# A change to a kernel

A Trainium2 kernel in raw Bass. Each change is traced through the code before it is run; then its result is given, and at the end why.

## The inputs

From the reference program:

~~~python
kernel_name = 'mk_adj_resnorm_d2_adj_r2_90fb25'
~~~

The reference program's inputs, by name, type and shape:

~~~text
x: float32 [64, 128, 128]
adj: float32 [128, 128]
L0_gnn_Wg0: float32 [128, 128]
L0_gnn_bg0: float32 [128]
L0_gnn_Wg1: float32 [128, 128]
L0_gnn_bg1: float32 [128]
L0_gnn_Wih: float32 [4, 512, 128]
L0_gnn_Whh: float32 [4, 512, 128]
L0_gnn_bih: float32 [4, 512]
L0_gnn_bhh: float32 [4, 512]
L1_gnn_W: float32 [128, 384]
~~~

## The kernel

This version passes the check below. Parts that the changes do not touch are left out, as marked.

~~~python
from contextlib import ExitStack
import concourse.bass as bass
from concourse import mybir
ALU = mybir.AluOpType
ACT = mybir.ActivationFunctionType
AX_X = mybir.AxisListType.X
F32 = mybir.dt.float32
F32R = mybir.dt.float32r
BF16 = mybir.dt.bfloat16
BATCH, STEPS, DIM = 64, 128, 128
P = 128
GB = 4
GROUPS = BATCH // GB
HEADS = 4
HEAD_DIM = DIM // HEADS
MAX_SKIP = 4
# ... lines 17 to 21 left out
WINDOWS = {p: STEPS // p for p in range(2, MAX_SKIP + 1)}
# ... lines 23 to 25 left out
def gates_of(step):
    return (GATE_I, GATE_G, GATE_O) if step == 0 else (GATE_F, GATE_I, GATE_G, GATE_O)
class Job:
    def __init__(self, p, pair, step, side, number, gates, later, turn, gates_of_last, distance, unsplit, unsplit_then, final):
        self.p, self.pair, self.step, self.side = p, pair, step, side
# ... lines 31 to 34 left out
        self.before = number - (distance - 1 + unsplit_then)
LAST_PAIR = {p: PAIRS[p] - 1 for p in PAIRS}
START = {2: (2, 6, 0)}
for _p in range(3, MAX_SKIP + 1):
# ... lines 39 to 44 left out
def body_jobs(p, pair):
    last = isinstance(pair, int) and pair == LAST_PAIR[p]
    final = last and p == MAX_SKIP
    after = (p + 1, 0) if last else (p, pair + 1)
    order = [(p, pair, step, side) for step in range(1, p - 1) for side in range(2)]
    order.append((p, pair, p - 1, 0))
    if not final:
        order.append((*after, 0, 0))
    order.append((p, pair, p - 1, 1))
    if not final:
        order.append((*after, 0, 1))
    place = {(0, 0): -3, (0, 1): -1}
    if p == 2 and isinstance(pair, int) and pair == 0:
# ... lines 58 to 62 left out
    for n, (p_, pair_, step, side) in enumerate(order):
        distance = n - place[step - 1, side] if step > 0 else 1
        jobs.append(Job(p_, pair_, step, side, pair * (2 * p) + (jobs0 + n), pair * (8 * (p - 1) + 6) + (gates0 + gates),
                        pair * (2 * (p - 1)) + (later0 + later), n % 2, gates_of_last, distance,
                        unsplit, unsplit_at.get((step - 1, side), 0), final))
        if step > 0:
            place[step, side], unsplit_at[step, side] = n, unsplit
            later += 1
        if p_ == MAX_SKIP and step == p_ - 1:
            unsplit += 1
        gates_of_last = len(gates_of(step))
        gates += gates_of_last
    return jobs
def reach(engine, semaphore, count):
    if not isinstance(count, int) or count > 0:
        engine.wait_ge(semaphore, count)
def build(nc, x, adj, Wg0, bg0, Wg1, bg1, Wih, Whh, bih, bhh, Wqkv, out):
    x_groups = x.rearrange("(g b) t d -> g t b d", b=GB)
    out_groups = out.rearrange("(g b) t d -> g t b d", b=GB)
    with ExitStack() as ctx:
        def sem(name):
            return ctx.enter_context(nc.semaphore(name))
        def sb(stack, name, shape, dtype=F32):
            return stack.enter_context(nc.sbuf_tensor(name, shape, dtype))
        bank = ctx.enter_context(nc.psum_tensor("bank", [P, 8, 512], F32))
        ident = sb(ctx, "ident", [P, P])
        ident_bf = sb(ctx, "ident_bf", [P, P], BF16)
        mask = sb(ctx, "mask", [P, 1, P], BF16)
# ... lines 91 to 110 stand in the diff
        rstd1 = [sb(ctx, f"rstd1{q}", [P, GB]) for q in range(2)]
# ... lines 112 to 121 stand in the diff
        adj_nat = sb(gcn_mem, "adj_nat", [P, P])
        adjT = sb(gcn_mem, "adjT", [P, P])
        wg0 = sb(gcn_mem, "wg0", [P, DIM])
        wg1 = sb(gcn_mem, "wg1", [P, DIM])
        bg0_rows = sb(gcn_mem, "bg0_rows", [P, DIM])
        bg1_rows = sb(gcn_mem, "bg1_rows", [P, DIM])
        bias0 = sb(gcn_mem, "bias0", [P, 1, DIM])
        bias1 = sb(gcn_mem, "bias1", [P, 1, P])
        raw = state[:].rearrange("k t b -> k (t b)")[:, 0:2 * MAX_SKIP * 4 * P].rearrange(
            "k (w p q r) -> k w p q r", w=2, p=MAX_SKIP, q=4)
        wih_raw, whh_raw = raw[:, 0], raw[:, 1]
        b_raw = sb(gcn_mem, "b_raw", [4 * MAX_SKIP, 2, P])
        b_sum = sb(gcn_mem, "b_sum", [4 * MAX_SKIP, P])
        ax = [sb(gcn_mem, f"ax{q}", [P, GB * STEPS]) for q in range(2)]
        pre0 = [sb(gcn_mem, f"pre0{q}", [P, GB, DIM]) for q in range(2)]
        h0 = [sb(gcn_mem, f"h0{q}", [P, GB, DIM]) for q in range(2)]
        ah = [sb(gcn_mem, f"ah{q}", [P, GB * STEPS]) for q in range(2)]
        pre1 = [sb(gcn_mem, f"pre1{q}", [P, GB * STEPS]) for q in range(2)]
        h1_hi = [sb(gcn_mem, f"h1_hi{q}", [P, GB * STEPS], F32R) for q in range(2)]
        h1_lo = [sb(gcn_mem, f"h1_lo{q}", [P, GB * STEPS], F32R) for q in range(2)]
        gcn_mem.close()
        step_mem = ExitStack()
# ... lines 144 to 146 left out
        cell = [sb(step_mem, f"cell{q}", [P, N]) for q in range(2)]
        cell_tanh = [sb(step_mem, f"cell_tanh{q}", [P, N]) for q in range(2)]
        hid = [sb(step_mem, f"hid{q}", [P, N]) for q in range(2)]
        hid_hi = [sb(step_mem, f"hid_hi{q}", [P, N], F32R) for q in range(2)]
        hid_lo = [sb(step_mem, f"hid_lo{q}", [P, N], F32R) for q in range(2)]
        step_mem.close()
        lstm_mem.close()
        attn_mem = ExitStack()
# ... lines 155 to 162 stand in the diff
        oT = [sb(attn_mem, f"oT{q}", [P, GB * STEPS]) for q in range(2)]
        z = [sb(attn_mem, f"z{q}", [P, GB, DIM]) for q in range(2)]
        res = [sb(attn_mem, f"res{q}", [P, GB, DIM]) for q in range(2)]
        neg_max = [sb(attn_mem, f"neg_max{q}", [P, HEADS]) for q in range(2)]
        den = [sb(attn_mem, f"den{q}", [P, GB * HEADS]) for q in range(2)]
        rden = [sb(attn_mem, f"rden{q}", [P, GB * HEADS, 1]) for q in range(2)]
        stats2 = [sb(attn_mem, f"stats2{q}", [P, GB, 6]) for q in range(2)]
        mv2 = [sb(attn_mem, f"mv2{q}", [P, GB, 2]) for q in range(2)]
        var2 = [sb(attn_mem, f"var2{q}", [P, GB]) for q in range(2)]
        rstd2 = [sb(attn_mem, f"rstd2{q}", [P, GB]) for q in range(2)]
        half_made, var1_done, var2_done = sem("half_made"), sem("var1_done"), sem("var2_done")
        adj_in, gcn_weights_in, lstm_weights_in = sem("adj_in"), sem("gcn_weights_in"), sem("lstm_weights_in")
        qkv_weights_in = sem("qkv_weights_in")
        x_in = [sem(f"x_in{q}") for q in range(2)]
        zeroed, ident_made, ident_bf_made = sem("zeroed"), sem("ident_made"), sem("ident_bf_made")
        prep_pe, adjT_done, prep_dve = sem("prep_pe"), sem("adjT_done"), sem("prep_dve")
        mask_made = sem("mask_made")
        ax_mm, ax_copied, xw_mm, pre0_done, h0_done = (sem(s) for s in ("ax_mm", "ax_copied", "xw_mm", "pre0_done", "h0_done"))
        ah_mm, ah_copied, hw_mm, pre1_done, hi1_done, lo1_done = (
            sem(s) for s in ("ah_mm", "ah_copied", "hw_mm", "pre1_done", "hi1_done", "lo1_done"))
        wT_mm, w_hi_done, w_lo_done = sem("wT_mm"), sem("w_hi_done"), sem("w_lo_done")
        bias_sum, bias_mm, bias_done = sem("bias_sum"), sem("bias_mm"), sem("bias_done")
        gate1_mm, gate1_done, cell1_done, tanh1_done, hid1_done, hid1_hi_done, pass1_done = (
            sem(s) for s in ("gate1_mm", "gate1_done", "cell1_done", "tanh1_done", "hid1_done", "hid1_hi_done", "pass1_done"))
        gate_mm, gate_done = sem("gate_mm"), sem("gate_done")
        in_cell_done, kept_done = sem("in_cell_done"), sem("kept_done")
        cell_done, tanh_done, hid_done, hid_hi_done, job_done = (
# ... lines 190 to 197 stand in the diff
            sem(s) for s in ("oT_done", "o_mm", "rden_done", "scaled_done", "z_done", "bn2_done", "mv2_done", "rstd2_done", "res_done"))
        stored = [sem(f"stored{q}") for q in range(2)]
        s_mm, max_done, exp_done, pT_mm, pT_done, pv_mm = (
            sem(s) for s in ("s_mm", "max_done", "exp_done", "pT_mm", "pT_done", "pv_mm"))
        QUADS = 2 * MAX_SKIP - 1
        quads = [(wih_raw, wih_hi, wih_lo, p) for p in range(MAX_SKIP)] + \
                [(whh_raw, whh_hi, whh_lo, p) for p in range(MAX_SKIP - 1)]
        def columns(buffer, p):
            return buffer[:, 0:WINDOWS[p] * CHUNK[p]].rearrange("k (w b) -> k w b", b=CHUNK[p])
        def window(buffer, j):
            n, p = CHUNK[j.p], j.p
            part = buffer[:, 0:WINDOWS[p] * p, :].rearrange("k (w s) b -> k w s b", s=p)
            return part[:, :, j.step, bass.ds(j.pair * (2 * n) + j.side * n, n)]
        HG_BANK, Q_BANK, K_BANK, O_BANK = 0, 1, 2, 3
        S_BANK, PT_BANK = (4, 5), (6, 7)
        AX_BANK, XW_BANK, AH_BANK, HW_BANK, GATE1_BANK, W_BANK = 0, 1, 2, 3, (4, 5, 6), (7, 4, 5, 6)
        def graph_schedule(engine, body):
            for g in range(4):
                body(g, g % 2)
            with engine.Fori(0, (GROUPS - 4) // 2) as i:
                for side in range(2):
                    body(i * 2 + (4 + side), side)
            for g in range(GROUPS, GROUPS + 4):
                body(g, g % 2)
# ... lines 222 to 228 stand in the diff
            for p in range(2, MAX_SKIP + 1):
                start = 1 if p == 2 else 0
                if start:
                    for j in body_jobs(p, 0):
                        job(j)
                if LAST_PAIR[p] - start > 1:
                    with engine.Fori(start, LAST_PAIR[p]) as pair:
                        for j in body_jobs(p, pair):
# ... lines 237 to 240 left out
                if p == MAX_SKIP:
                    between(-1)
                for n, j in enumerate(body_jobs(p, LAST_PAIR[p])):
                    job(j)
                    if p == MAX_SKIP:
                        between(n)
        def attention_schedule(engine, body, first):
            for g in range(first, 4):
                body(g, g % 2)
            with engine.Fori(0, (GROUPS - 6) // 2) as i:
                for side in range(2):
                    body(i * 2 + (4 + side), side)
            for g in range(GROUPS - 2, GROUPS + 2):
                body(g, g % 2)
        def exists(g):
            return not isinstance(g, int) or 0 <= g < GROUPS
        block = ctx.enter_context(nc.Block())
        @block.sync
        def _(sp):
            sp.dma_start(adj_nat[:], adj).then_inc(adj_in, 16)
            def load_x(g, q):
                reach(sp, ax_mm, g - 1)
                sp.dma_start(xr[q][:], x_groups[g]).then_inc(x_in[q], 16)
            load_x(0, 0)
            sp.dma_start(bg0_rows[:], bg0.partition_broadcast(P)).then_inc(gcn_weights_in, 16)
            sp.dma_start(bg1_rows[:], bg1.partition_broadcast(P)).then_inc(gcn_weights_in, 16)
            load_x(1, 1)
            with sp.Fori(0, GROUPS // 2 - 1) as i:
                for q in range(2):
                    load_x(i * 2 + (2 + q), q)
            def piece_loads(g, q):
                if exists(g + 2):
                    if isinstance(g, int) and g < 0:
                        sp.wait_ge(ax_mm, GROUPS)
                    reach(sp, y_done, g + 1)
                    sp.dma_start(xr[q][:], x_groups[g + 2]).then_inc(x_in[q], 16)
            def piece_keys(g, q):
                if exists(g + 1):
# ... lines 279 to 289 stand in the diff
                    sp.dma_start(out_groups[g - 2], res[q][:]).then_inc(stored[q], 16)
            def body(g, q):
                piece_loads(g, q)
                piece_keys(g, q)
                piece_store(g, q)
            attention_schedule(sp, body, -2)
            for q in range(2):
                sp.wait_ge(stored[q], 16 * GROUPS // 2)
        @block.gpsimd
        def _(pool):
            pool.memset(ident[:], 0.0).then_inc(zeroed, 1)
# ... lines 301 to 311 stand in the diff
                c = columns(cell[j.side], j.p)
                pool.wait_ge(gate_done, j.gates + 1)
                pool.tensor_tensor(c, columns(gate[j.turn][GATE_F], j.p), c, ALU.mult).then_inc(kept_done, 1)
            def gather_state(g, q):
                if not exists(g):
                    return
                reach(pool, hgT_mm, g - 1)
# ... lines 319 to 333 left out
            def between(n):
                if n == -1:
                    pool.wait_ge(hid_done, START[MAX_SKIP][0] + 2 * (MAX_SKIP - 2) + 1)
# ... lines 337 to 352 left out
        def _(pe):
# ... lines 354 to 361 left out
            def product(out_bank, hi, lo, x_hi, x_lo, first, last):
                pe.matmul(out_bank, lo, x_hi, start=first, stop=False)
                pe.matmul(out_bank, hi, x_lo, start=False, stop=False)
                return pe.matmul(out_bank, hi, x_hi, start=False, stop=last)
            def adj_x(g, q):
# ... lines 367 to 369 left out
                reach(pe, ax_copied, g)
                for b in range(GB):
                    mm = pe.matmul(bank[:, AX_BANK, b * P:(b + 1) * P], xr[q][:, b, :], adjT[:], start=True, stop=True)
                mm.then_inc(ax_mm, 1)
            def adj_h(g, q):
# ... lines 375 to 377 left out
                reach(pe, ah_copied, g)
                for b in range(GB):
                    mm = pe.matmul(bank[:, AH_BANK, b * P:(b + 1) * P], h0[q][:, b, :], adjT[:], start=True, stop=True)
                mm.then_inc(ah_mm, 1)
            def times_wg0(g, q):
# ... lines 383 to 385 left out
                reach(pe, pre0_done, g)
                for b in range(GB):
                    mm = pe.matmul(bank[:, XW_BANK, b * P:(b + 1) * P], ax[q][:, b * P:(b + 1) * P], wg0[:], start=True, stop=True)
                mm.then_inc(xw_mm, 1)
            def times_wg1(g, q):
# ... lines 391 to 393 left out
                reach(pe, pre1_done, g)
                pe.matmul(bank[:, HW_BANK, :], wg1[:], ah[q][:], start=True, stop=True).then_inc(hw_mm, 1)
            def pass1_gates(g, q):
                if not exists(g):
                    return
                if isinstance(g, int) and g == 0:
                    pe.wait_ge(w_lo_done, QUADS)
                    pe.wait_ge(bias_done, 1)
# ... lines 402 to 408 stand in the diff
                    raw, p = quads[n][0], quads[n][3]
                    if n == 0:
                        pe.wait_ge(lstm_weights_in, 16 * 4)
                        pe.wait_ge(bias_sum, 1)
                        pe.transpose(bank[:, W_BANK[0], 0:4 * MAX_SKIP], b_sum[:],
                                     ident[0:4 * MAX_SKIP, 0:4 * MAX_SKIP]).then_inc(bias_mm, 1)
                        pe.wait_ge(bias_done, 1)
                    reach(pe, w_lo_done, n - 3)
                    for k in QUARTERS:
                        mm = pe.transpose(bank[:, W_BANK[n % 4], k * P:(k + 1) * P], raw[:, p, k, :], ident[:])
                    mm.then_inc(wT_mm, 1)
# ... lines 420 to 428 left out
            def job(j):
                p = j.p
                whole = isinstance(j.number, int)
                if whole and j.number == 0:
                    pe.wait_ge(pass1_done, 4)
                    pe.wait_ge(pre1_done, GROUPS)
                if whole and j.number == 1:
                    pe.wait_ge(gate1_done, 3 * GROUPS)
                if whole and j.number == 3:
                    pe.wait_ge(pass1_done, GROUPS)
                if j.final and j.step == 1 and j.side == 0:
                    pe.wait_ge(gate_done, j.gates)
                if not (whole and j.number < 2) and not j.final:
                    pe.wait_ge(gate_done, j.gates - j.gates_of_last)
                x_hi, x_lo = (window(s, j) for s in (state_hi, state_lo))
                gates = gates_of(j.step)
                outs = {k: columns(bank[:, (4 if j.final else j.turn * 4) + k, :], p) for k in gates}
# ... lines 446 to 459 stand in the diff
                    return
                pe.wait_ge(hg_done, g + 1)
                reach(pe, x1T_done, g)
                for b in range(GB):
                    mm = pe.transpose(bank[:, HG_BANK, b * P:(b + 1) * P], hg[q][:, b, :], ident[:])
                mm.then_inc(hgT_mm, 1)
            def piece_x1T(g, q):
# ... lines 467 to 469 left out
                for b in range(GB):
                    mm = pe.transpose(bank[:, HG_BANK, b * P:(b + 1) * P], x1[q][:, b, :], ident[:])
                mm.then_inc(x1T_mm, 1)
            def piece_qk(g, q):
                if not exists(g):
                    return
                if isinstance(g, int) and g == 0:
                    pe.wait_ge(qkv_weights_in, 16)
                pe.wait_ge(x1T_done, g + 1)
                reach(pe, scaled_done, g - 2)
                pe.matmul(bank[:, K_BANK, :], wqkv[:, DIM:2 * DIM], x1T[q][:], start=True, stop=True).then_inc(k_mm, 1)
                reach(pe, v_done, g)
                pe.matmul(bank[:, Q_BANK, :], wqkv[:, 0:DIM], x1T[q][:], start=True, stop=True).then_inc(q_mm, 1)
# ... lines 483 to 489 stand in the diff
                mm.then_inc(v_mm, 1)
            def piece_o(g, q):
# ... lines 492 to 498 stand in the diff
            def scores(g, q, b):
                if not exists(g):
                    return
                n = g * GB + b
                if b == 0:
                    pe.wait_ge(k_in[q], g * 32 + (64 - 32 * q))
                reach(pe, exp_done, n - 1)
                if isinstance(g, int) and g == 0 and b == 0:
                    pe.wait_ge(gate_done, ALL_GATES)
# ... lines 508 to 515 stand in the diff
                n = g * GB + b
                pe.wait_ge(exp_done, n + 1)
                reach(pe, pT_done, n - 1)
                for h in range(HEADS):
                    mm = pe.transpose(bank[:, PT_BANK[b % 2], h * P:(h + 1) * P], probs[b % 2][:, h, :], ident[:])
                mm.then_inc(pT_mm, 1)
            def values(g, q, b):
                if not exists(g):
# ... lines 524 to 526 left out
                if b == 0:
                    pe.wait_ge(v_done, g + 1)
                    reach(pe, oT_done, g)
                for h in range(HEADS):
                    rows = slice(h * HEAD_DIM, (h + 1) * HEAD_DIM)
                    mm = pe.matmul(bank[rows, O_BANK, b * P:(b + 1) * P], v[q][:, b, rows], probsT[b % 2][:, h, :],
                                   start=True, stop=True)
                mm.then_inc(pv_mm, 1)
            def between(n):
# ... lines 536 to 539 left out
                if n == 3:
                    piece_hgT(1, 1)
                    piece_qk(0, 0)
                if n == 4:
                    piece_v(0, 0)
            lstm_schedule(pe, job, between)
            def body(g, q):
                r = (q + 1) % 2
                scores(g, q, 0)
                piece_x1T(g + 1, r)
# ... lines 550 to 558 stand in the diff
                piece_v(g + 1, r)
                values(g - 1, r, 3)
                scores(g, q, 3)
                turn_probs(g, 1)
                piece_o(g - 1, r)
                values(g, q, 0)
            attention_schedule(pe, body, 0)
        @block.scalar
        def _(act):
# ... lines 568 to 573 left out
            act.dma_start(whh_raw[:, 0:MAX_SKIP - 1], Whh[1:MAX_SKIP].rearrange("p (q r) k -> r p q k", r=P)).then_inc(
# ... lines 575 to 577 left out
            act.copy(ident_bf[:], ident[:]).then_inc(ident_bf_made, 1)
            def copy_ax(g, q):
# ... lines 580 to 582 left out
                reach(act, xw_mm, g - 1)
                act.copy(ax[q][:], bank[:, AX_BANK, :]).then_inc(ax_copied, 1)
            def relu0(g, q):
# ... lines 586 to 588 left out
                reach(act, ah_mm, g - 1)
                act.activation(h0[q][:], pre0[q][:], ACT.Relu).then_inc(h0_done, 1)
            def copy_ah(g, q):
# ... lines 592 to 594 left out
                reach(act, hw_mm, g - 1)
                act.copy(ah[q][:], bank[:, AH_BANK, :]).then_inc(ah_copied, 1)
            def relu1(g, q):
# ... lines 598 to 600 left out
                reach(act, gate1_mm, (g - 1) * 3)
                act.activation(h1_hi[q][:], pre1[q][:], ACT.Relu).then_inc(hi1_done, 1)
            def pass1_gates(g, q):
                if not exists(g):
                    return
                for n, k in enumerate(gates_of(0)):
                    act.wait_ge(gate1_mm, g * 3 + (n + 1))
                    act.activation(gate1[q][n][:], bank[:, GATE1_BANK[n], :], GATE_FUNCTION[k],
                                   bias=gate_bias[:, k:k + 1]).then_inc(gate1_done, 1)
            def pass1_tanh(g, q):
                if not exists(g):
                    return
                act.wait_ge(cell1_done, g + 1)
                act.activation(cell1_tanh[q][:], cell1[q][:], ACT.Tanh).then_inc(tanh1_done, 1)
            def split_weights(g):
                for n in weight_quads(g):
                    hi, p = quads[n][1], quads[n][3]
                    if n == 0:
                        act.wait_ge(bias_mm, 1)
# ... lines 620 to 626 stand in the diff
                copy_ax(g, q)
                split_weights(g)
                pass1_gates(g - 3, r)
                copy_ah(g - 1, r)
                pass1_tanh(g - 3, r)
                relu0(g, q)
            graph_schedule(act, graph_body)
            def job(j):
                p = j.p
                if not (isinstance(j.number, int) and j.number < 2):
                    act.wait_ge(hid_done, j.number - 1)
                for n, k in enumerate(gates_of(j.step)):
                    act.wait_ge(gate_mm, j.gates + (n + 1))
                    act.activation(columns(gate[j.turn][k], p), columns(bank[:, (4 if j.final else j.turn * 4) + k, :], p), GATE_FUNCTION[k],
                                   bias=gate_bias[:, 4 * (p - 1) + k:4 * (p - 1) + k + 1]).then_inc(gate_done, 1)
                act.wait_ge(cell_done, j.number + 1)
                act.activation(columns(cell_tanh[j.turn], p), columns(cell[j.side], p), ACT.Tanh).then_inc(tanh_done, 1)
            def copy_x1T(g, q):
                if not exists(g):
                    return
# ... lines 647 to 664 stand in the diff
                n = g * GB + b
                act.wait_ge(max_done, n + 1)
                reach(act, pT_mm, n - 1)
                if b == 0:
                    reach(act, rden_done, g - 1)
                for h in range(HEADS):
                    e = act.activation(probs[b % 2][:, h, :], bank[:, S_BANK[b % 2], h * P:(h + 1) * P], ACT.Exp,
                                       bias=neg_max[b % 2][:, h:h + 1], accum_out=den[q][:, b * HEADS + h:b * HEADS + h + 1])
                e.then_inc(exp_done, 1)
            def copy_pT(g, b):
                if not exists(g):
                    return
                n = g * GB + b
                act.wait_ge(pT_mm, n + 1)
                reach(act, pv_mm, n - 1)
                act.copy(probsT[b % 2][:], bank[:, PT_BANK[b % 2], :].rearrange("j (h i) -> j h i", h=HEADS)).then_inc(pT_done, 1)
            def between(n):
# ... lines 682 to 702 stand in the diff
        def _(dve):
            dve.wait_ge(adj_in, 16)
            dve.tensor_scalar(mask[:, 0, :], adj_nat[:], 0.0, MASKED, ALU.is_equal, ALU.mult).then_inc(mask_made, 1)
            dve.wait_ge(prep_pe, 1)
            dve.tensor_copy(adjT[:], bank[:, 0, 0:P]).then_inc(adjT_done, 1)
            dve.wait_ge(prep_pe, 3)
            dve.tensor_copy(bias0[:, 0, :], bank[:, 1, 0:P]).then_inc(prep_dve, 1)
            dve.tensor_copy(bias1[:, 0, :], bank[:, 3, 0:P]).then_inc(prep_dve, 1)
# ... lines 711 to 713 left out
            def add0(g, q):
# ... lines 715 to 717 left out
                reach(dve, h0_done, g - 1)
                dve.tensor_tensor(pre0[q][:], bank[:, XW_BANK, :].rearrange("t (b d) -> t b d", b=GB),
                                  bias0[:].to_broadcast([P, GB, DIM]), ALU.add).then_inc(pre0_done, 1)
            def add1(g, q):
# ... lines 722 to 724 left out
                reach(dve, lo1_done, g - 1)
                dve.tensor_tensor(pre1[q][:].rearrange("k (b t) -> k b t", b=GB),
                                  bank[:, HW_BANK, :].rearrange("k (b t) -> k b t", b=GB),
                                  bias1[:].to_broadcast([P, GB, STEPS]), ALU.add).then_inc(pre1_done, 1)
            def low1(g, q):
# ... lines 730 to 732 left out
                dve.scalar_tensor_tensor(out=h1_lo[q][:], in0=pre1[q][:], scalar=0.0, in1=h1_hi[q][:].bitcast(F32),
                                         op0=ALU.max, op1=ALU.subtract).then_inc(lo1_done, 1)
            def pass1_cell(g, q):
# ... lines 736 to 738 left out
                dve.tensor_tensor(cell1[q][:], gate1[q][0][:], gate1[q][1][:], ALU.mult).then_inc(cell1_done, 1)
            def group_states(buffer, g):
                return buffer[:, :, bass.ds(g * GB, GB)].rearrange("k t b -> k b t")
            def pass1_hidden(g, q):
# ... lines 743 to 746 left out
                dve.tensor_tensor(group_states(state, g), gate1[q][2][:].rearrange("k (b t) -> k b t", b=GB),
                                  cell1_tanh[q][:].rearrange("k (b t) -> k b t", b=GB), ALU.mult).then_inc(hid1_done, 1)
# ... lines 749 to 752 left out
                dve.tensor_copy(group_states(state_hi, g), group_states(state, g)).then_inc(hid1_hi_done, 1)
            def pass1_lo(g, q):
                if not exists(g):
                    return
                dve.wait_ge(hid1_hi_done, g + 1)
                dve.tensor_tensor(group_states(state_lo, g), group_states(state, g), group_states(state_hi, g).bitcast(F32),
                                  ALU.subtract).then_inc(pass1_done, 1)
            def split_weights(g):
# ... lines 761 to 768 stand in the diff
                pass1_hi(g - 4, q)
                low1(g - 2, q)
                pass1_lo(g - 4, q)
                split_weights(g)
                pass1_cell(g - 3, r)
                add0(g, q)
                pass1_hidden(g - 3, r)
            graph_schedule(dve, graph_body)
            def job(j):
# ... lines 778 to 780 left out
                if j.step == 0:
                    dve.wait_ge(gate_done, j.gates + 2)
                    dve.tensor_tensor(c, i_, g_, ALU.mult).then_inc(cell_done, 1)
                else:
                    new = columns(in_cell[j.turn], p)
                    dve.wait_ge(gate_done, j.gates + 3)
                    dve.tensor_tensor(new, i_, g_, ALU.mult).then_inc(in_cell_done, 1)
# ... lines 788 to 790 left out
                if j.step == p - 1:
                    full, hi, lo = (window(s, j) for s in (state, state_hi, state_lo))
                else:
                    full, hi, lo = (columns(s[j.side], p) for s in (hid, hid_hi, hid_lo))
                dve.wait_ge(tanh_done, j.number + 1)
                dve.tensor_tensor(full, o_, columns(cell_tanh[j.turn], p), ALU.mult).then_inc(hid_done, 1)
                if p == MAX_SKIP and j.step == p - 1:
                    return
                dve.wait_ge(hid_done, j.number + 1)
                dve.tensor_copy(hi, full).then_inc(hid_hi_done, 1)
                dve.wait_ge(hid_hi_done, j.split + 1)
                dve.tensor_tensor(lo, full, hi.bitcast(F32), ALU.subtract).then_inc(job_done, 1)
            def maximum(g, b):
# ... lines 804 to 806 left out
                dve.wait_ge(s_mm, n + 1)
                reach(dve, exp_done, n - 1)
                dve.tensor_reduce(neg_max[b % 2][:], bank[:, S_BANK[b % 2], :].rearrange("i (h j) -> i h j", h=HEADS),
# ... lines 810 to 823 left out
            def residual1(g, q):
# ... lines 825 to 827 left out
                dve.wait_ge(x_in[q], g * 8 + (16 - 8 * q) + 16 * (GROUPS // 2))
                reach(dve, x1_done, (g - 1) * GB)
# ... lines 830 to 832 left out
                partial_stats(y[q], stats1[q], bn1_done)
            def norm1(g, q):
                if not exists(g):
                    return
                dve.wait_ge(rstd1_done, g + 1)
                reach(dve, x1_kept, g - 1)
                reach(dve, x1T_mm, g - 1)
# ... lines 840 to 856 stand in the diff
                dve.wait_ge(exp_done, (g + 1) * GB)
                dve.reciprocal(rden[q][:, :, 0], den[q][:]).then_inc(rden_done, 1)
            def residual2(g, q):
                if not exists(g):
                    return
                dve.wait_ge(o_mm, g + 1)
                dve.wait_ge(rden_done, g + 1)
                dve.tensor_tensor(z[q][:].rearrange("t b (h d) -> t (b h) d", h=HEADS),
                                  bank[:, K_BANK, :].rearrange("t (c d) -> t c d", d=HEAD_DIM),
                                  rden[q][:].to_broadcast([P, GB * HEADS, HEAD_DIM]), ALU.mult).then_inc(scaled_done, 1)
                dve.wait_ge(scaled_done, g + 1)
# ... lines 868 to 871 left out
            def norm2(g, q):
# ... lines 873 to 875 left out
                reach(dve, stored[q], g * 8 - 8 * q)
                for b in range(GB):
                    last = dve.tensor_scalar(res[q][:, b, :], z[q][:, b, :], mv2[q][:, b, 0:1], rstd2[q][:, b:b + 1],
                                             ALU.subtract, ALU.mult)
                last.then_inc(res_done, 1)
            def between(n):
                if n == 0:
                    residual1(0, 0)
                    dve.wait_ge(bn1_done, 1)
                    mean_var(0, stats1[0], mv1[0], mv1_done)
                if n == 1:
                    norm1(0, 0)
                if n == 3:
# ... lines 889 to 896 stand in the diff
                r = (q + 1) % 2
                maximum(g, 0)
                reciprocal(g - 1, r)
                residual2(g - 2, q)
# ... lines 901 to 914 stand in the diff
           "L0_gnn_bih", "L0_gnn_bhh", "L1_gnn_W")
def kernel(**inputs):
    import numpy as np
    import concourse.bacc as bacc
    from concourse.bass_utils import run_bass_kernel_spmd
    nc = bacc.Bacc("TRN2", target_bir_lowering=False, num_devices=1)
    arrays, args = {}, []
    for name in _INPUTS:
        a = np.ascontiguousarray(inputs[name])
        arrays[f"in_{name}"] = a
        args.append(nc.dram_tensor(f"in_{name}", a.shape, mybir.dt.from_np(a.dtype), kind="ExternalInput").ap())
    args.append(nc.dram_tensor("out_dram", (BATCH, STEPS, DIM), F32, kind="ExternalOutput").ap())
# ... lines 927 to 929 left out
~~~

## The check

Each version is built for the chip and then run in the instruction-level simulator with its race detector on. The run must end, and the outputs must be finite and agree with the reference within bounds. A version can fail by a data race, a semaphore race, a deadlock, NaN or inf, wrong values, a read of memory that it has not written, or a refusal by the build. The simulator fills memory that was never written with NaN and refuses most reads of bytes that still belong to an earlier tile.

## Change 1, to the kernel above

~~~diff
--- before.py
+++ after.py
@@ -91,20 +91,28 @@
         wqkv = sb(ctx, "wqkv", [P, 3 * DIM])
         xr = [sb(ctx, f"xr{q}", [P, GB, DIM]) for q in range(2)]
         state = sb(ctx, "state", [P, STEPS, BATCH])
-        k_diag = [sb(ctx, f"k_diag{q}", [P, GB, HEADS, STEPS]) for q in range(2)]
         gate_bias = sb(ctx, "gate_bias", [P, 4 * MAX_SKIP])
-        pass1_mem = ExitStack()
-        gate1 = [[sb(pass1_mem, f"gate1{q}{k}", [P, GB * STEPS]) for k in range(3)] for q in range(2)]
-        cell1 = [sb(pass1_mem, f"cell1{q}", [P, GB * STEPS]) for q in range(2)]
-        cell1_tanh = [sb(pass1_mem, f"cell1_tanh{q}", [P, GB * STEPS]) for q in range(2)]
-        pass1_mem.close()
+        k_diag = [sb(ctx, "k_diag0", [P, 2 * GB, HEADS, STEPS], F32R)]
+        def weights(stack, name, p):
+            return sb(stack, f"{name}{p}", [P, 4, P], F32R)
+        early_mem = ExitStack()
+        wih_hi = [weights(early_mem, "wih_hi", p) for p in range(1, MAX_SKIP)]
+        wih_lo = [weights(early_mem, "wih_lo", p) for p in range(1, MAX_SKIP)]
+        whh_hi = [weights(early_mem, "whh_hi", p) for p in range(2, MAX_SKIP)]
+        whh_lo = [weights(early_mem, "whh_lo", p) for p in range(2, MAX_SKIP)]
+        cell1_tanh = [sb(early_mem, f"cell1_tanh{q}", [P, GB * STEPS]) for q in range(2)]
+        cell1 = [sb(early_mem, f"cell1{q}", [P, GB * STEPS]) for q in range(2)]
+        gate1 = [[sb(early_mem, f"gate1{q}{k}", [P, GB * STEPS]) for k in range(3)] for q in range(2)]
+        early_mem.close()
         hg = [sb(ctx, f"hg{q}", [P, GB, STEPS]) for q in range(2)]
         y = [sb(ctx, f"y{q}", [P, GB, DIM]) for q in range(2)]
         x1 = [sb(ctx, f"x1{q}", [P, GB, DIM]) for q in range(2)]
         x1T = [sb(ctx, "x1T0", [P, GB * STEPS])]
-        qT = [sb(ctx, "qT0", [P, GB * STEPS])]
-        kT = [sb(ctx, "kT0", [P, GB, STEPS])]
+        q_hi = [sb(ctx, "q_hi0", [P, GB * STEPS], F32R)]
+        q_lo = [sb(ctx, "q_lo0", [P, GB * STEPS], F32R)]
+        k_parts = [sb(ctx, "k_parts0", [P, 2 * GB, STEPS], F32R)]
         v = [sb(ctx, "v0", [P, GB, DIM])]
+        k_diag.append(sb(ctx, "k_diag1", [P, 2 * GB, HEADS, STEPS], F32R))
         stats1 = [sb(ctx, f"stats1{q}", [P, GB, 6]) for q in range(2)]
         mv1 = [sb(ctx, f"mv1{q}", [P, GB, 2]) for q in range(2)]
         var1 = [sb(ctx, f"var1{q}", [P, GB]) for q in range(2)]
@@ -112,10 +120,10 @@
         minus_half = sb(ctx, "minus_half", [P, GB])
         eps = sb(ctx, "eps", [P, GB])
         lstm_mem = ExitStack()
-        wih_hi = sb(lstm_mem, "wih_hi", [P, MAX_SKIP, 4, P], F32R)
-        wih_lo = sb(lstm_mem, "wih_lo", [P, MAX_SKIP, 4, P], F32R)
-        whh_hi = sb(lstm_mem, "whh_hi", [P, MAX_SKIP - 1, 4, P], F32R)
-        whh_lo = sb(lstm_mem, "whh_lo", [P, MAX_SKIP - 1, 4, P], F32R)
+        wih_hi.append(weights(lstm_mem, "wih_hi", MAX_SKIP))
+        wih_lo.append(weights(lstm_mem, "wih_lo", MAX_SKIP))
+        whh_hi.append(weights(lstm_mem, "whh_hi", MAX_SKIP))
+        whh_lo.append(weights(lstm_mem, "whh_lo", MAX_SKIP))
         state_hi = sb(lstm_mem, "state_hi", [P, STEPS, BATCH], F32R)
         state_lo = sb(lstm_mem, "state_lo", [P, STEPS, BATCH], F32R)
         gcn_mem = ExitStack()
@@ -155,8 +163,9 @@
         ctx.enter_context(attn_mem)
         x1_all = sb(attn_mem, "x1_all", [P, BATCH, DIM])
         x1T.append(sb(attn_mem, "x1T1", [P, GB * STEPS]))
-        qT.append(sb(attn_mem, "qT1", [P, GB * STEPS]))
-        kT.append(sb(attn_mem, "kT1", [P, GB, STEPS]))
+        q_hi.append(sb(attn_mem, "q_hi1", [P, GB * STEPS], F32R))
+        q_lo.append(sb(attn_mem, "q_lo1", [P, GB * STEPS], F32R))
+        k_parts.append(sb(attn_mem, "k_parts1", [P, 2 * GB, STEPS], F32R))
         v.append(sb(attn_mem, "v1", [P, GB, DIM]))
         probs = [sb(attn_mem, f"probs{q}", [P, HEADS, STEPS]) for q in range(2)]
         probsT = [sb(attn_mem, f"probsT{q}", [P, HEADS, STEPS]) for q in range(2)]
@@ -190,8 +199,9 @@
             sem(s) for s in ("cell_done", "tanh_done", "hid_done", "hid_hi_done", "job_done"))
         hg_done, hgT_mm, y_done, bn1_done, mv1_done, rstd1_done, x1_done, x1_kept = (
             sem(s) for s in ("hg_done", "hgT_mm", "y_done", "bn1_done", "mv1_done", "rstd1_done", "x1_done", "x1_kept"))
-        x1T_mm, x1T_done, q_mm, qT_done, k_mm, kT_done, v_mm, v_done = (
-            sem(s) for s in ("x1T_mm", "x1T_done", "q_mm", "qT_done", "k_mm", "kT_done", "v_mm", "v_done"))
+        x1T_mm, x1T_done, q_mm, q_hi_done, q_lo_done, k_mm, k_hi_done, k_lo_done, v_mm, v_done = (
+            sem(s) for s in ("x1T_mm", "x1T_done", "q_mm", "q_hi_done", "q_lo_done", "k_mm", "k_hi_done", "k_lo_done",
+                             "v_mm", "v_done"))
         k_zeroed = sem("k_zeroed")
         k_in = [sem(f"k_in{q}") for q in range(2)]
         oT_done, o_mm, rden_done, scaled_done, z_done, bn2_done, mv2_done, rstd2_done, res_done = (
@@ -222,7 +232,7 @@
         def weight_quads(g):
             if not isinstance(g, int) or g > 2:
                 return ()
-            return ((0, 1), (2, 3, 4), (5, 6))[g]
+            return ((), (0, 1, 2), (3, 4, 5, 6))[g]
         def lstm_schedule(engine, job, between):
             for j in first_jobs():
                 job(j)
@@ -279,11 +289,12 @@
                     r = (q + 1) % 2
                     if isinstance(g, int) and g < 1:
                         sp.wait_ge(k_zeroed, r + 1)
-                    sp.wait_ge(kT_done, g + 2)
+                    sp.wait_ge(k_lo_done, g + 2)
                     reach(sp, s_mm, (g - 1) * GB + GB)
                     for h in range(HEADS):
                         rows = slice(h * HEAD_DIM, (h + 1) * HEAD_DIM)
-                        sp.dma_start(k_diag[r][rows, :, h, :], kT[r][rows, :, :]).then_inc(k_in[r], 16)
+                        sp.dma_start(k_diag[r][rows, :, h, :].bitcast(F32),
+                                     k_parts[r][rows, :, :].bitcast(F32)).then_inc(k_in[r], 16)
             def piece_store(g, q):
                 if exists(g - 2):
                     sp.wait_ge(res_done, g - 1)
@@ -301,11 +312,12 @@
             pool.wait_ge(zeroed, 1)
             pool.affine_select(out=ident[:], in_=ident[:], compare_op=ALU.not_equal, fill=1.0, base=0,
                                pattern=[[-1, P]], channel_multiplier=1).then_inc(ident_made, 1)
-            for q in range(2):
-                pool.memset(k_diag[q][:], 0.0).then_inc(k_zeroed, 1)
+            pool.memset(k_diag[0][:].bitcast(F32), 0.0).then_inc(k_zeroed, 1)
             pool.memset(minus_half[:], -0.5).then_inc(half_made, 1)
             pool.memset(eps[:], EPS).then_inc(half_made, 1)
             pool.wait_ge(half_made, 2)
+            pool.wait_ge(pass1_done, GROUPS)
+            pool.memset(k_diag[1][:].bitcast(F32), 0.0).then_inc(k_zeroed, 1)
             def job(j):
                 if j.step == 0:
                     return
@@ -402,7 +414,7 @@
                 pe.wait_ge(lo1_done, g + 1)
                 reach(pe, gate1_done, g * 3)
                 for n, k in enumerate(gates_of(0)):
-                    product(bank[:, GATE1_BANK[n], :], wih_hi[:, 0, k, :], wih_lo[:, 0, k, :], h1_hi[q][:], h1_lo[q][:], True,
+                    product(bank[:, GATE1_BANK[n], :], wih_hi[0][:, k, :], wih_lo[0][:, k, :], h1_hi[q][:], h1_lo[q][:], True,
                             True).then_inc(gate1_mm, 1)
             def turn_weights(g):
                 for n in weight_quads(g):
@@ -446,14 +458,14 @@
                 for n, k in enumerate(gates):
                     if j.final and not (j.step == 1 and j.side == 0):
                         pe.wait_ge(gate_done, j.gates - j.gates_of_last + n + 1)
-                    mm = product(outs[k], wih_hi[:, p - 1, k, :], wih_lo[:, p - 1, k, :], x_hi, x_lo, True, j.step == 0)
+                    mm = product(outs[k], wih_hi[p - 1][:, k, :], wih_lo[p - 1][:, k, :], x_hi, x_lo, True, j.step == 0)
                     if j.step == 0:
                         mm.then_inc(gate_mm, 1)
                 if j.step > 0:
                     pe.wait_ge(job_done, j.before)
                     h_hi, h_lo = (columns(s[j.side], p) for s in (hid_hi, hid_lo))
                     for k in gates:
-                        product(outs[k], whh_hi[:, p - 2, k, :], whh_lo[:, p - 2, k, :], h_hi, h_lo, False,
+                        product(outs[k], whh_hi[p - 2][:, k, :], whh_lo[p - 2][:, k, :], h_hi, h_lo, False,
                                 True).then_inc(gate_mm, 1)
             def piece_hgT(g, q):
                 if not exists(g):
@@ -483,7 +495,7 @@
             def piece_v(g, q):
                 if not exists(g):
                     return
-                pe.wait_ge(qT_done, g + 1)
+                pe.wait_ge(q_lo_done, g + 1)
                 for b in range(GB):
                     mm = pe.matmul(bank[:, Q_BANK, b * P:(b + 1) * P], x1T[q][:, b * P:(b + 1) * P],
                                    wqkv[:, 2 * DIM:3 * DIM], start=True, stop=True)
@@ -492,7 +504,7 @@
                 if not exists(g):
                     return
                 pe.wait_ge(oT_done, g + 1)
-                reach(pe, kT_done, g + 3 if not isinstance(g, int) else min(g + 3, GROUPS))
+                reach(pe, k_lo_done, g + 3 if not isinstance(g, int) else min(g + 3, GROUPS))
                 for b in range(GB):
                     mm = pe.transpose(bank[:, K_BANK, b * P:(b + 1) * P], oT[q][:, b * P:(b + 1) * P], ident[:])
                 mm.then_inc(o_mm, 1)
@@ -508,8 +520,10 @@
                     pe.wait_ge(mask_made, 1)
                     pe.wait_ge(ident_bf_made, 1)
                 out_bank = bank[:, S_BANK[b % 2], :].rearrange("i (h j) -> i h j", h=HEADS)
-                pe.matmul(out_bank, qT[q][:, b * P:(b + 1) * P], k_diag[q][:, b, :, :], start=True, stop=False)
-                pe.matmul(out_bank, ident_bf[:], mask[:].to_broadcast([P, HEADS, P]), start=False, stop=True).then_inc(s_mm, 1)
+                pe.matmul(out_bank, ident_bf[:], mask[:].to_broadcast([P, HEADS, P]), start=True, stop=False)
+                tokens = slice(b * P, (b + 1) * P)
+                product(out_bank, q_hi[q][:, tokens], q_lo[q][:, tokens], k_diag[q][:, b, :, :], k_diag[q][:, GB + b, :, :],
+                        False, True).then_inc(s_mm, 1)
             def turn_probs(g, b):
                 if not exists(g):
                     return
@@ -550,9 +564,9 @@
                 turn_probs(g - 1, 2)
                 values(g - 1, r, 1)
                 scores(g, q, 1)
+                piece_qk(g + 1, r)
                 turn_probs(g - 1, 3)
                 piece_hgT(g + 2, q)
-                piece_qk(g + 1, r)
                 values(g - 1, r, 2)
                 scores(g, q, 2)
                 turn_probs(g, 0)
@@ -620,7 +634,7 @@
                         act.copy(gate_bias[:], bank[:, W_BANK[0], 0:4 * MAX_SKIP]).then_inc(bias_done, 1)
                         act.wait_ge(bias_done, 1)
                     act.wait_ge(wT_mm, n + 1)
-                    act.copy(hi[:, p, :, :], bank[:, W_BANK[n % 4], :].rearrange("k (q r) -> k q r", q=4)).then_inc(w_hi_done, 1)
+                    act.copy(hi[p][:], bank[:, W_BANK[n % 4], :].rearrange("k (q r) -> k q r", q=4)).then_inc(w_hi_done, 1)
             def graph_body(g, q):
                 r = (q + 1) % 2
                 relu1(g - 2, q)
@@ -647,18 +661,29 @@
                 act.wait_ge(x1T_mm, g + 1)
                 reach(act, v_mm, g - 1)
                 act.copy(x1T[q][:], bank[:, HG_BANK, :]).then_inc(x1T_done, 1)
-            def copy_qT(g, q):
+            def high_k(g, q):
+                if not exists(g):
+                    return
+                act.wait_ge(k_mm, g + 1)
+                reach(act, k_in[q], g * 32 - 32 * q)
+                act.copy(k_parts[q][:, 0:GB, :], bank[:, K_BANK, :].rearrange("k (b t) -> k b t", b=GB)).then_inc(k_hi_done, 1)
+            def high_q(g, q):
                 if not exists(g):
                     return
                 act.wait_ge(q_mm, g + 1)
                 reach(act, s_mm, (g - 1) * GB)
-                act.mul(qT[q][:], bank[:, Q_BANK, :], HEAD_DIM ** -0.5).then_inc(qT_done, 1)
-            def copy_kT(g, q):
-                if not exists(g):
-                    return
-                act.wait_ge(k_mm, g + 1)
-                reach(act, k_in[q], g * 32 - 32 * q)
-                act.copy(kT[q][:], bank[:, K_BANK, :].rearrange("k (b t) -> k b t", b=GB)).then_inc(kT_done, 1)
+                act.mul(q_hi[q][:], bank[:, Q_BANK, :], HEAD_DIM ** -0.5).then_inc(q_hi_done, 1)
+            def copy_v(g, q):
+                if not exists(g):
+                    return
+                act.wait_ge(v_mm, g + 1)
+                reach(act, pv_mm, (g - 1) * GB)
+                act.copy(v[q][:], bank[:, Q_BANK, :].rearrange("t (b d) -> t b d", b=GB)).then_inc(v_done, 1)
+            def copy_oT(g, q):
+                if not exists(g):
+                    return
+                act.wait_ge(pv_mm, (g + 1) * GB)
+                act.copy(oT[q][:], bank[:, O_BANK, :]).then_inc(oT_done, 1)
             def exponentials(g, q, b):
                 if not exists(g):
                     return
@@ -682,21 +707,25 @@
                 if n == 2:
                     copy_x1T(0, 0)
                 if n == 3:
-                    copy_kT(0, 0)
-                    copy_qT(0, 0)
+                    high_k(0, 0)
+                    high_q(0, 0)
+                if n == 4:
+                    copy_v(0, 0)
             lstm_schedule(act, job, between)
             def body(g, q):
                 r = (q + 1) % 2
                 copy_x1T(g + 1, r)
                 exponentials(g, q, 0)
                 copy_pT(g - 1, 2)
+                high_k(g + 1, r)
                 exponentials(g, q, 1)
-                copy_kT(g + 1, r)
-                copy_qT(g + 1, r)
+                high_q(g + 1, r)
                 copy_pT(g - 1, 3)
                 exponentials(g, q, 2)
                 copy_pT(g, 0)
+                copy_oT(g - 1, r)
                 exponentials(g, q, 3)
+                copy_v(g + 1, r)
                 copy_pT(g, 1)
             attention_schedule(act, body, 0)
         @block.vector
@@ -761,8 +790,8 @@
                 for n in weight_quads(g):
                     _, hi, lo, p = quads[n]
                     dve.wait_ge(w_hi_done, n + 1)
-                    dve.tensor_tensor(lo[:, p, :, :], bank[:, W_BANK[n % 4], :].rearrange("k (q r) -> k q r", q=4),
-                                      hi[:, p, :, :].bitcast(F32), ALU.subtract).then_inc(w_lo_done, 1)
+                    dve.tensor_tensor(lo[p][:], bank[:, W_BANK[n % 4], :].rearrange("k (q r) -> k q r", q=4),
+                                      hi[p][:].bitcast(F32), ALU.subtract).then_inc(w_lo_done, 1)
             def graph_body(g, q):
                 r = (q + 1) % 2
                 add1(g - 2, q)
@@ -840,17 +869,18 @@
                 for b in range(GB):
                     dve.tensor_scalar(x1[q][:, b, :], y[q][:, b, :], mv1[q][:, b, 0:1], rstd1[q][:, b:b + 1],
                                       ALU.subtract, ALU.mult).then_inc(x1_done, 1)
-            def copy_v(g, q):
-                if not exists(g):
-                    return
-                dve.wait_ge(v_mm, g + 1)
-                reach(dve, pv_mm, (g - 1) * GB)
-                dve.tensor_copy(v[q][:], bank[:, Q_BANK, :].rearrange("t (b d) -> t b d", b=GB)).then_inc(v_done, 1)
-            def copy_oT(g, q):
-                if not exists(g):
-                    return
-                dve.wait_ge(pv_mm, (g + 1) * GB)
-                dve.tensor_copy(oT[q][:], bank[:, O_BANK, :]).then_inc(oT_done, 1)
+            def low_k(g, q):
+                if not exists(g):
+                    return
+                dve.wait_ge(k_hi_done, g + 1)
+                dve.tensor_tensor(k_parts[q][:, GB:2 * GB, :], bank[:, K_BANK, :].rearrange("k (b t) -> k b t", b=GB),
+                                  k_parts[q][:, 0:GB, :].bitcast(F32), ALU.subtract).then_inc(k_lo_done, 1)
+            def low_q(g, q):
+                if not exists(g):
+                    return
+                dve.wait_ge(q_hi_done, g + 1)
+                dve.scalar_tensor_tensor(out=q_lo[q][:], in0=bank[:, Q_BANK, :], scalar=HEAD_DIM ** -0.5,
+                                         in1=q_hi[q][:].bitcast(F32), op0=ALU.mult, op1=ALU.subtract).then_inc(q_lo_done, 1)
             def reciprocal(g, q):
                 if not exists(g):
                     return
@@ -889,8 +919,9 @@
                     residual1(1, 1)
                     dve.wait_ge(bn1_done, 2)
                     mean_var(1, stats1[1], mv1[1], mv1_done)
+                    low_k(0, 0)
+                    low_q(0, 0)
                 if n == 4:
-                    copy_v(0, 0)
                     norm1(1, 1)
             lstm_schedule(dve, job, between)
             def body(g, q):
@@ -901,14 +932,14 @@
                 stats_ready(g - 2, bn2_done)
                 maximum(g, 1)
                 mean_var(g - 2, stats2[q], mv2[q], mv2_done)
+                low_k(g + 1, r)
                 residual1(g + 2, q)
                 stats_ready(g + 2, bn1_done)
                 maximum(g, 2)
                 mean_var(g + 2, stats1[q], mv1[q], mv1_done)
+                low_q(g + 1, r)
                 norm2(g - 2, q)
-                copy_oT(g - 1, r)
                 maximum(g, 3)
-                copy_v(g + 1, r)
                 norm1(g + 2, q)
             attention_schedule(dve, body, 0)
 _INPUTS = ("x", "adj", "L0_gnn_Wg0", "L0_gnn_bg0", "L0_gnn_Wg1", "L0_gnn_bg1", "L0_gnn_Wih", "L0_gnn_Whh",
~~~

### Trace

1. Hunks in order.
- SBUF: `k_diag0` becomes F32R `[P, 8, 4, 128]`; new `early_mem` holds the p<4 weights and the pass-1 tiles, then closes; `q_hi0`, `q_lo0`, `k_parts0`, `k_diag1` follow in `ctx`.
- `lstm_mem`: only the p=4 weights remain.
- `attn_mem`: `q_hi1`, `q_lo1`, `k_parts1`.
- Semaphores `q_hi_done`, `q_lo_done`, `k_hi_done`, `k_lo_done` replace `qT_done`, `kT_done`.
- `weight_quads`: `((), (0, 1, 2), (3, 4, 5, 6))`.
- SP: waits `k_lo_done`; DMA `k_parts` to `k_diag` as F32.
- Pool: `k_diag[1]` zeroed after `pass1_done >= GROUPS`.
- PE: list indexing of weights; `piece_v`, `piece_o` wait on the lo semaphores; `scores` mask first, then `product`; `piece_qk` moves ahead of `turn_probs(g-1, 3)`.
- ACT: `high_k`, `high_q`, `copy_v`, `copy_oT`; new body order.
- DVE: `low_k`, `low_q`; the two copies leave.

2. Layout in KiB per partition, taking a closed stack's bytes as reused by the next tensors. `early_mem`: `wih_hi1..3` 0-6, `wih_lo1..3` 6-12, `whh_hi2..3` 12-16, `whh_lo2..3` 16-20, `cell1_tanh` 20-24, `cell1` 24-28, `gate1` 28-40. On top: `hg` 0-4, `y` 4-8, `x1` 8-12, `x1T0` 12-14, `q_hi0` 14-16, `q_lo0` 16-18, `k_parts0` 18-22, `v0` 22-24, `k_diag1` 24-40. The totals match at 40; the stats tiles lie above.

3. Space. Before: `k_diag` 16, overlay max(20, 20), weights 28: 64. After: 16 + 40 + 8 = 64. The LSTM phase is unchanged. `attn_mem` grows 4 KiB while its base falls: base before about 39.3 + 16 + 20, after 39.3 + 16 + 40, so it rises 20 to about 96. Contents: `x1_all` 32, `x1T1` 2, q 4, `k_parts1` 4, `v1` 2, probs 8, `oT`/`z`/`res` 12: 64, ending near 160, under the 208 KiB usable in the Trainium skill's "SBUF — State Buffer". What `attn_mem` overlays shifts: p=4 weights 0-8, `state_hi` 8-40, `state_lo` 40-72 under `x1_all` 0-32, the index-1 tiles 32-44, `probs` onward 44-64. All their printed writers run in the attention bodies (`high_k(1)` in ACT body 0, after ACT's last job waited on `gate_mm`); the `x1_all` writer is left out.

4. Does `k_diag[1]`'s memset clobber `cell1`/`gate1`? It follows `pool.wait_ge(pass1_done, GROUPS)`. `pass1_lo(15)` waits `hid1_hi_done`, behind the hidden product that waited for the tanh of `cell1`, so readers of both tiles have finished. Pool's first job comes later; DVE reaches `pass1_done = 16` in its graph bodies with no need of a pool job. SP waits `k_zeroed >= 2` before writing `k_diag[1]` (g=0, r=1): ordered.

5. Do `hg`, `y`, `x1`, `q_*0`, `k_parts0` overwrite weights still in use? They cover p≤3 weights only. Pool's `between(-1)` waits `hid_done >= START[4][0] + 5`, a p=4 job, whose gates PE computed after every p=3 matmul; matmuls complete in program order per the Trainium skill's "PSUM — Partial Sum Buffer". The other writers come in `between(0..4)` of the final pair, each behind a PE semaphore (`hgT_mm`, `x1T_mm`, `k_mm`, `q_mm`, `v_mm`), directly or through another engine. `k_parts0` over `cell1_tanh0` is written long after pass 1. The p=4 jobs read `wih_*[3]`, `whh_*[2]`, the `lstm_mem` entries.

6. `weight_quads`. Quads 0-2 in body 1, 3-6 in body 2; `pass1_gates(0)` in body 3 waits `w_lo_done >= 7`. Banks `W_BANK[n % 4]`: 7,4,5,6,7,4,5; quad 4 waits `reach(pe, w_lo_done, 1)`, which needs ACT and DVE `split_weights(1)`, reached in body 1 after `copy_ax(1)`, and quads 5, 6 need `w_lo_done` 2, 3 from the same body. No split waits on a later PE instruction in the printed lines; PE's graph body is left out. `quads` holds the lists after the appends, so `hi[p]` resolves.

7. K_BANK. `k_mm(g)` then `high_k` (ACT), then `low_k` waits `k_hi_done`, so the two readers never overlap. Next writer: `piece_o(g-1)` in body g needs `k_lo_done >= g+2`, i.e. `low_k(g+1)` in DVE body g. `k_mm(g+1)` waits `scaled_done >= g-1`, `residual2(g-2)`, which needs `o_mm` of body g-1. For g=15, `piece_o(14)` waits min(17,16)=16, met by `low_k(15)` in body 14.

8. Q_BANK. `q_mm(g+1)` waits `v_done >= g+1`, `copy_v(g)` in ACT body g-1 (g=0: `between(4)`). `piece_v` waits `q_lo_done`, which follows `q_hi_done`. Chain closed.

9. `k_parts` and `k_diag`. `high_k(2, 0)` waits `k_in[0] >= 64`, the four DMAs of group 0; `low_k` inherits it. SP at g=1 waits `k_lo_done >= 3` and `s_mm >= 4`, so group 0's scores are done before `k_diag[0]` is refilled. Both sides are F32, so no cast on the SP queue; shapes are 32×8×128 each. `scores` waits `k_in[q] >= 32g + 64 - 32q`: 64, 64, 128 for g=0,1,2.

10. Does `scores` see `q_lo`? It waits on `k_in`, not on `q_lo_done`, but `piece_v(g)` precedes it on PE and waits `q_lo_done >= g+1`. Write-after-read: `high_q(2)` waits `s_mm >= 4`, and `low_q` follows `q_hi_done`. `s_mm` sits on the last `product` matmul.

11. Accumulation. The mask matmul has `start=True` over all 512 columns; three terms add lo·hi + hi·lo + hi·hi with `k_diag[:, b]` hi and `[:, GB+b]` lo, matching `k_parts`. The off-diagonal zeros come from both memsets. The scale enters both `q_hi` and `q_lo`. F32R tiles are now written through F32 bitcasts by memset and DMA; whether the build demands a rounding producer, the Trainium skill does not say.

12. `copy_oT(g-1)` on ACT has no wait against PE's read of `oT[r]` by `piece_o(g-3)`. It waits `pv_mm >= 4g`, raised by a matmul issued after `piece_o(g-3)` in body g-2, so completion order covers it. `values(g, q, 0)` waits `oT_done >= g` before rewriting O_BANK.

13. Cycles in body g. PE: s0, x1T, tp(g-1,2), val1, s1, qk, tp(g-1,3), hgT, val2, s2, tp(g,0), v, val3, s3, tp(g,1), o, val0. ACT `high_k(g+1)` needs `k_mm`: qk needs `x1T_done` (first in ACT's body), s1 needs `exp_done >= 4g` (previous body), val1 a copy from the previous body. `exp(g,1)` needs `max(g,1)`, DVE before `low_k`. `high_q` then `copy_pT(g-1,3)`, after tp(g-1,3). `exp(g,2)` needs `max(g,2)`, behind `residual1(g+2)` (hgT, issued before s2) and `low_k`. `piece_v` needs `low_q`, which follows `max(g,2)` and `mean_var`; s2 precedes v. `copy_oT(g-1)` needs val3, which follows v and needs `copy_pT(g-1,3)`, earlier on ACT. `copy_v` needs `v_mm`, done. `norm2(g-2)` moved behind `low_q`, whose inputs do not depend on a store. Every wait points backward.

14. `between(3)`: DVE `low_k(0)` needs ACT `high_k(0)` and PE `piece_qk(0)`, which needs `copy_x1T(0)` at n=2. PE's job 4 waits `job_done` from jobs before DVE's `between(3)`; `piece_v(0)` comes after. In final jobs the gates use banks 4-7, clear of banks 1, 2.

15. No certain fault appears. The riskiest new access is the `k_diag[1]` memset over `cell1`/`gate1`, closed by `pool.wait_ge(pass1_done, GROUPS)`; next is the weight overlay, closed by the `hid_done` wait in `between(-1)`. Residual risks are a build objection to bitcast-written F32R and the shifted `x1_all` overlay. A pass is expected.

Verdict before the run: it passes the check (chance of passing: 66 in 100).

### Result

The version failed with a data race.

~~~text
PsumBankConflict: PSUM bank conflict (core 0): PE WRITE(bank) and the earlier DVE READ(bank) both use PSUM bank 2, partitions 0-31, and nothing orders them: the earlier instruction is DVE instruction #893 and engine PE is only synchronized with DVE instructions through #891.
Prior Instruction I-4863 : DVE TensorTensor wait:S[rden_done]>=15 out=[dt.float32@z0_set:[[512, 128], [1, 512]]] in=[dt.float32@bank_set+1024:[[4096, 128], [1, 512]], dt.float32@rden0_set:[[16, 128], [1, 16], [0, 32]]] op=AluOpType.mult  update:S[scaled_done]++1
Current Instruction I-2494 :  PE Matmult wait:S[k_lo_done]>=16 out=[dt.float32@bank_set+1024:[[4096, 128], [1, 128]]] in=[dt.float32@ident_set:[[128, 128], [1, 128]], dt.float32@oT1_set:[[512, 128], [1, 128]]] start_tensor_calc=True stop_tensor_calc=True is_transpose=True tile_size=(128, 128) tile_position=(0, 0) 
~~~

## Trying a fix

The message sets two accesses to bank 2, `K_BANK`, against each other. The DVE read, #893, waits `rden_done` >= 15: it is `residual2(14)`. The PE write reads `oT1` and waits `k_lo_done` >= 16: it is `piece_o(15)`; PE is ordered only through DVE #891. Formerly `copy_oT(15)` stood on DVE behind `residual2(14)` in body 16, so `oT_done` ordered them. Moving it to ACT removed that. The `k_lo_done` wait covers g up to 13; for g=14 the `exp_done` wait in `scores(15, 1, 3)` leads back past `residual2(13)`. For g=15 the count is capped at 16, reached in body 14, and no scores remain. `piece_o(g)` must wait for `residual2(g-1)`, hence `scaled_done` >= g. Waiting there keeps `copy_oT` on ACT.

~~~diff
--- before.py
+++ after.py
@@ -506,4 +506,5 @@
                 pe.wait_ge(oT_done, g + 1)
                 reach(pe, k_lo_done, g + 3 if not isinstance(g, int) else min(g + 3, GROUPS))
+                reach(pe, scaled_done, g)
                 for b in range(GB):
                     mm = pe.transpose(bank[:, K_BANK, b * P:(b + 1) * P], oT[q][:, b * P:(b + 1) * P], ident[:])
~~~

`scaled_done` >= g counts `residual2(0)` to `residual2(g-1)`, so the last of their bank reads precedes every `piece_o(g)`. No cycle appears: `residual2(g-1)` needs `o_mm` >= g and `rden_done` >= g, both from body g, and stands early in DVE's body g+1, while `piece_o(g)` is late in PE's. The next increment needs `o_mm` >= g+1, after the wait. No memory is added. The remaining risk is a fault hidden in the last groups or in the final values. Chance of passing: 88 in 100.

The patched version passed the check.

The run confirms that the added wait clears the conflict and that no later fault shows in the check; the patched version was not run on a chip. The patch cures the fault. For `piece_o` of groups 1 to 14 the order already held, so the wait adds none there. It gives up only the racing overlap at `piece_o(15)` and keeps `copy_oT` on ACT. No further printed place needs the same wait.

## Why change 1 failed

The rule is from the Trainium skill's "PSUM — Partial Sum Buffer": two engines on one bank × quadrant at once raise `PSUM_COLLISION`, and reads return wrong data. A chip is exposed too if DVE lags far enough that the write meets the read or comes before it (not run).

The trace in hindsight. Step 7 stopped short: "For g=15, `piece_o(14)` waits min(17,16)=16, met by `low_k(15)` in body 14." That sentence is true, but it asks only whether the wait can be met, and it ends at body 15. `range(GROUPS - 2, GROUPS + 2)` runs bodies 14 to 17, so `piece_o(15)` stands in body 16 and was not examined. The step ordered `piece_o` only against `low_k`. The `scaled_done` wait that it cites is in `piece_qk`, which `if not exists(g): return` skips from body 15 on.

Step 12 examined the moved `copy_oT` only for `oT[r]` and `O_BANK`. It did not ask what else `oT_done` had implied while DVE raised it.

Step 15's "No certain fault appears" is therefore false. Step 3's "its base falls" is false too: the step's own sum shows the base of `attn_mem` rising by 20 KiB, which has no bearing on the fault.

To carry over. When an instruction that raises a semaphore moves to another engine, list what preceded it on the old engine and check that each waiter is still ordered after those accesses that conflict with what it does next. Do this in the pipeline's tail bodies too, where `exists(g)` drops the neighbouring pieces and a capped count is already met.
